# A change to a kernel

A Trainium2 kernel in Tile for eight cores. Each change is traced through the code before it is run; then its result is given, and at the end why.

## The inputs

From the reference program:

~~~python
kernel_name = 'mk_conv_preact_d2_conv_nchw64_e97c25'
_drawn_inputs = setup_float32
def setup_float32(seed: int = 0):
    np.random.seed(seed)
    _w = jnp.asarray
    def _rec_inputs():
        import jax
        import jax.numpy as jnp
        _gk = jax.random.key(0)
        x = -0.000125 + 0.9999 * jax.random.normal(jax.random.fold_in(_gk, 1), (8, 64, 256, 256), jnp.float32)
        return x
    x = _rec_inputs()
    def _L0_conv_setup():
        import jax, jax.numpy as jnp
        import numpy as np
        MODES1 = 32
        MODES2 = 32
        def _dct1_last(x):
            ext = jnp.concatenate([x, x[..., -2:0:-1]], axis=-1)
            return jnp.fft.rfft(ext, axis=-1).real.astype(x.dtype)
        def _dct1_2d(x):
            x = _dct1_last(x)
            x = jnp.swapaxes(x, -1, -2)
            x = _dct1_last(x)
            return jnp.swapaxes(x, -1, -2)
        key = jax.random.key(0)
        k1, k2, k3 = jax.random.split(key, 3)
        B, Cin, Cout, H, W = (8, 64, 64, 256, 256)
        scale = 1.0 / (Cin * Cout)
        x = jax.random.normal(k1, (B, Cin, H, W), dtype=jnp.float32)
        weights1 = scale * jax.random.uniform(k2, (Cin, Cout, MODES1, MODES2), dtype=jnp.float32)
        weights2 = scale * jax.random.uniform(k3, (Cin, Cout, MODES1, MODES2), dtype=jnp.float32)
        return {'x': x, 'weights1': weights1, 'weights2': weights2}
    _L0_conv_all = _L0_conv_setup()
    _L0_conv_in = {k: v for k, v in _L0_conv_all.items() if k in ('weights1', 'weights2', )}
    del _L0_conv_all
    def _L1_conv_setup():
        import jax, jax.numpy as jnp
        import numpy as np
        key = jax.random.key(0)
        k1, k2 = jax.random.split(key)
        B, H, W, D, K = (32, 64, 64, 64, 1024)
        x = jax.random.normal(k1, (B, H, W, D), dtype=jnp.float32)
        embeddings = jax.random.normal(k2, (D, K), dtype=jnp.float32) * 0.1
        return {'x': x, 'embeddings': embeddings}
    _L1_conv_all = _L1_conv_setup()
    _L1_conv_in = {k: v for k, v in _L1_conv_all.items() if k in ('embeddings', )}
    del _L1_conv_all
    return {
        "x": x,
        "L0_conv_weights1": _L0_conv_in["weights1"],
        "L0_conv_weights2": _L0_conv_in["weights2"],
        "L1_conv_embeddings": _L1_conv_in["embeddings"],
    }
def setup_float32(seed=0):
    import zlib
    import numpy as np
    out = dict(_drawn_inputs(seed))
    spreads = {}
    factors = {'L1_conv_embeddings': 35.263}
    for name, (base, spread) in spreads.items():
        noise = np.random.default_rng([zlib.crc32(name.encode()), seed]).standard_normal(out[name].shape)
        drawn = base * np.exp(spread * noise) if base else spread * noise
        out[name] = jnp.asarray(drawn.astype(out[name].dtype))
    for name, factor in factors.items():
        out[name] = (out[name] * factor).astype(out[name].dtype)
    return out
def setup_inputs():
    return {k: jnp.asarray(v).astype(jnp.bfloat16) for k, v in setup_float32(0).items()}
~~~

## The kernel

This version passes the check below.

~~~python
import numpy as np
import concourse.bass as bass
from concourse import mybir
from concourse.kernels.custom_comms.mesh import tile_mesh_alltoall_device
DT = mybir.dt
ALU = mybir.AluOpType
ACT = mybir.ActivationFunctionType
GROUPS = [list(range(8))]
NCH = 64
HW = 256
NCODE = 1024
PAIRS = 32
SHARED = [[c, c + 1] for c in range(0, 48, 2)] + [[c] for c in range(48, 64)]
def input_shard_spec():
    return {
        "x": (("core_a", "core_b", "hbm"), None, None, None),
        "L0_conv_weights1": (None, None, ("core_a", "core_b", "hbm"), None),
        "L0_conv_weights2": (None, None, ("core_a", "core_b", "hbm"), None),
    }
def _tables():
    n = np.arange(256)
    wn = np.full(256, 2.0)
    wn[0] = wn[255] = 1.0
    k1 = np.concatenate([np.arange(32), np.arange(224, 256)])
    k2 = np.arange(32)
    c1 = np.cos(np.pi * np.outer(n, k1) / 255.0)
    c2 = np.cos(np.pi * np.outer(n, k2) / 255.0)
    ks = np.arange(64).reshape(2, 32).T.reshape(-1)
    d1 = np.concatenate([(wn[:, None] * c1)[:, ks], (c1 * wn[k1][None, :])[:, ks]], axis=1).reshape(2, 128, 128).transpose(1, 0, 2)
    d2 = np.concatenate([wn[:, None] * c2, c2 * wn[k2][None, :]], axis=1).reshape(2, 128, 64).transpose(1, 0, 2)
    d2o = (c2 * wn[k2][None, :]).T
    kk = np.arange(64) // 2
    k1q = np.where(np.arange(64) % 2 == 0, kk, 224 + kk)
    d1o = np.zeros((128, 2, 256))
    d1o[:64, 0] = d1o[64:, 1] = np.cos(np.pi * np.outer(k1q, n) / 255.0) * wn[k1q][:, None]
    p = np.arange(128)
    fold = (p[:, None] % 64 == np.arange(64)[None, :]) * 1.0
    gmask = ((p[:, None] % 64) // 2 == np.arange(32)[None, :]) * 1.0
    sel = np.zeros((128, 3))
    sel[64, 0] = sel[65, 1] = sel[66, 2] = 1.0
    cf = np.concatenate([fold, gmask, sel], axis=1)
    f16 = [np.ascontiguousarray(a, dtype=np.float16) for a in (d1, d2, d2o, d1o)]
    return f16, np.ascontiguousarray(cf, dtype=np.float32)
def kernel(tc, ins, outs):
    nc = tc.nc
    x, w1, w2, emb = (ins[k] for k in ("x", "L0_conv_weights1", "L0_conv_weights2", "L1_conv_embeddings"))
    out = outs[0]
    f32, f16, bf16 = DT.float32, DT.float16, DT.bfloat16
    ET = mybir.EngineType
    AX = mybir.AxisListType
    tabs, cf_np = _tables()
    c_d1, c_d2, c_d2o, c_d1o = (nc.inline_tensor(t, name=f"c_t{i}") for i, t in enumerate(tabs))
    c_cf = nc.inline_tensor(cf_np, name="c_cf")
    c_id = nc.inline_tensor(np.eye(128, dtype=np.float16), name="c_id")
    first = nc.sync.partition_id() == 0
    table = nc.dram_tensor("code_table", [NCODE, 64], bf16)
    gat = [nc.dram_tensor(f"gat{c}", [128, 8, 512], bf16) for c in range(NCH - 1)]
    tail = [nc.dram_tensor(f"tail{hb}", [128, 8, 256], bf16) for hb in range(2)]
    NPK, NYT = 4, 2
    with (
        tc.sbuf_pool(name="const", bufs=1) as cp,
        tc.sbuf_pool(name="big", bufs=1) as bp,
        tc.manual_schedule(engines={ET.PE, ET.Activation, ET.DVE, ET.Pool}),
    ):
        d1 = cp.tile([128, 2, 128], f16, name="d1")
        d2 = cp.tile([128, 2, 64], f16, name="d2")
        d2o = cp.tile([32, 256], f16, name="d2o")
        d1o = cp.tile([128, 2, 256], f16, name="d1o")
        ident = cp.tile([128, 128], bf16, name="ident")
        cf = cp.tile([128, 99], f32, name="cf")
        fold, gmask, selm = cf[:, 0:64], cf[:, 64:96], cf[:, 96:99]
        ones = cp.tile([128, 128], f32, name="ones")
        embs = cp.tile([64, NCODE], bf16, name="embs")
        rhs = cp.tile([128, NCODE], bf16, name="rhs")
        yT = [cp.tile([128, 4, 2, 128], f16, name=f"yT{i}") for i in range(NYT)]
        sigma = cp.tile([128, 1], f32, name="sigma")
        ms = cp.tile([128, 5], f32, name="ms")
        aff = cp.tile([128, 2, PAIRS], f32, name="aff")
        xs = [bp.tile([128, 8, 2, 256], bf16, name=f"xs{g}") for g in range(8)]
        nc.scalar.dma_start(d1[:], c_d1[:])
        for g in range(8):
            src = x[0, 8 * g:8 * g + 8].rearrange("c (b p) w -> p c b w", p=128)
            for c in range(0, 8, 2):
                nc.sync.dma_start(
                    out=xs[g][:, c:c + 2].rearrange("p c b w -> p (c b) w"),
                    in_=src[:, c:c + 2].rearrange("p c b w -> p (c b) w"))
        nc.gpsimd.dma_start(embs[:], emb[:])
        nc.gpsimd.dma_start(ident[:], c_id[:])
        nc.gpsimd.dma_start(d2[:], c_d2[:])
        nc.gpsimd.dma_start(cf[:], c_cf[:])
        nc.gpsimd.dma_start(d2o[:], c_d2o[:])
        nc.gpsimd.dma_start(d1o[:], c_d1o[:])
        def xc(c):
            return xs[c // 8][:, c % 8]
        pk = [bp.tile([128, NCODE], DT.int32, name=f"pk{i}") for i in range(NPK)]
        Ps = bp.tile([128, 1024], f32, name="Ps")
        Mr = bp.tile([128, 8, 128], bf16, name="Mr")
        nc.vector.memset(ones[:], 1.0)
        nc.scalar.activation(ms[:, 4:5], ones[:, 0:1], ACT.Sqrt)
        with tc.sbuf_pool(name="pro", bufs=1) as pro:
            wts = pro.tile([128, 64, 4, 32], bf16, name="wts")
            wf = pro.tile([128, 128, 64], bf16, name="wf")
            nc.sync.dma_start(wts[0:64].rearrange("p o x y -> p o (x y)"), w1.rearrange("i o x y -> i o (x y)"))
            nc.sync.dma_start(wts[64:128].rearrange("p o x y -> p o (x y)"), w2.rearrange("i o x y -> i o (x y)"))
            e32 = pro.tile([64, NCODE], f32, name="e32")
            v = pro.tile([128, NCODE], f32, name="v")
            mm = pro.tile([128, 4], f32, name="mm")
            hi = pro.tile([128, NCODE], bf16, name="hi")
            mid = pro.tile([128, NCODE], bf16, name="mid")
            lo = pro.tile([128, NCODE], bf16, name="lo")
            tsb = pro.tile([128, 8, 64], bf16, name="tsb")
            nc.gpsimd.memset(rhs[64:128, :], 0.0)
            nc.gpsimd.tensor_tensor(e32[:], embs[:], embs[:], ALU.mult)
            nc.gpsimd.tensor_copy(rhs[0:64, :], embs[:])
            for t in yT:
                nc.gpsimd.memset(t[64:128], 0.0)
            T = pro.tile([128, 2, 128, 64], bf16, name="T")
            Tm = pro.tile([128, NCH, 2], f32, name="Tm")
            ssx = pro.tile([128, PAIRS, 2], f32, name="ssx")
            st = pro.tile([128, 2, PAIRS, 2, 2], f32, name="st")
            jk = [pro.tile([128, 1024], bf16, name=f"jk{i}") for i in range(2)]
            q = slice(64, 67)
            with tc.psum_pool(name="ps1", bufs=4) as pp, tc.psum_pool(name="ps0", bufs=1) as p0:
                esq = p0.tile([128, NCODE], f32, name="esq")
                tps = p0.tile([128, 8, 64], bf16, name="tps")
                for g in range(PAIRS):
                    tp = pp.tile([128, 2, 2, 128], f32, name="tp")
                    for ci in range(2):
                        for wb in range(2):
                            for hb in range(2):
                                nc.tensor.matmul(tp[:, ci, wb], xc(2 * g + ci)[:, hb, 128 * wb:128 * wb + 128], d1[:, hb], start=hb == 0, stop=hb == 1)
                    nc.scalar.copy(T[:, :, :, 2 * g:2 * g + 2], tp[:].rearrange("p c b k -> p b k c"))
                    nc.vector.tensor_copy(Tm[:, 2 * g:2 * g + 2], tp[:, :, :, 64])
                    xg = xs[g // 4][:, 2 * (g % 4):2 * (g % 4) + 2].rearrange("p c b w -> p (c b w)")
                    if g in (8, 12) or (g % 3 == 1 and g < 28):
                        nc.scalar.activation(jk[0][:], xg, ACT.Square, accum_out=ssx[:, g, 1:2])
                    else:
                        nc.vector.scalar_tensor_tensor(jk[1][:], xg, 1.0, xg, ALU.mult, ALU.mult, accum_out=ssx[:, g, 1:2])
                    if g == 7:
                        for h in range(2):
                            nc.tensor.matmul(esq[:, 512 * h:512 * h + 512], ones[0:64, :], e32[:, 512 * h:512 * h + 512], start=True, stop=True)
                        for k in range(8):
                            nc.tensor.transpose(tps[:, k], embs[:, 128 * k:128 * k + 128], ident[0:64, 0:64])
                    if g == 8:
                        nc.vector.tensor_reduce(out=mm[:, 0:1], in_=esq[:], axis=AX.X, op=ALU.min)
                        nc.vector.tensor_scalar(mm[:, 2:3], mm[:, 0:1], 0.4375, None, ALU.mult)
                        nc.scalar.copy(tsb[:], tps[:])
                        nc.gpsimd.dma_start(table.rearrange("(k p) d -> p k d", p=128), tsb[:])
                    if g == 10:
                        nc.vector.tensor_scalar(v[q], esq[q], -0.5, mm[q, 2:3], ALU.mult, ALU.add)
                        nc.gpsimd.tensor_copy(hi[q], v[q])
                        nc.gpsimd.tensor_tensor(v[q], v[q], hi[q], ALU.subtract)
                        nc.gpsimd.tensor_copy(mid[q], v[q])
                        nc.gpsimd.tensor_tensor(v[q], v[q], mid[q], ALU.subtract)
                        nc.gpsimd.tensor_copy(lo[q], v[q])
                        nc.gpsimd.tensor_scalar(hi[q], hi[q], selm[q, 0:1], None, ALU.mult)
                        nc.gpsimd.tensor_scalar(mid[q], mid[q], selm[q, 1:2], None, ALU.mult)
                        nc.gpsimd.tensor_scalar(lo[q], lo[q], selm[q, 2:3], None, ALU.mult)
                        nc.gpsimd.tensor_tensor(hi[q], mid[q], hi[q], ALU.add)
                        nc.gpsimd.tensor_tensor(rhs[q, :], lo[q], hi[q], ALU.add)
                    if g == 12:
                        nc.vector.tensor_reduce(out=mm[:, 1:2], in_=esq[:], axis=AX.X, op=ALU.max)
                    if g == 14:
                        nc.scalar.activation(mm[:, 3:4], mm[:, 1:2], ACT.Sqrt)
                    if g == 16:
                        nc.vector.tensor_scalar(mm[:, 3:4], mm[:, 3:4], 363.0 / 60000.0, None, ALU.mult)
                        nc.vector.scalar_tensor_tensor(mm[:, 3:4], mm[:, 1:2], 0.5 / 60000.0, mm[:, 3:4], ALU.mult, ALU.add)
                        nc.vector.tensor_scalar(mm[:, 3:4], mm[:, 3:4], 1.0, None, ALU.max)
                        nc.vector.reciprocal(sigma[:], mm[:, 3:4])
            with tc.psum_pool(name="ps2", bufs=1) as pp:
                Xs = pro.tile([128, 8, 128], bf16, name="Xs")
                Xr = pro.tile([128, 8, 128], bf16, name="Xr")
                Ms = pro.tile([128, 8, 128], bf16, name="Ms")
                def rows(dst, kind, ks):
                    for k in ks:
                        for wb in range(2):
                            cols = T[:, wb, 64 * kind + 2 * k:64 * kind + 2 * k + 2].rearrange("p s c -> p (s c)")
                            nc.tensor.matmul(dst[:, 32 * k:32 * k + 32], cols, d2[:, wb, 32 * kind:32 * kind + 32], start=wb == 0, stop=wb == 1)
                nc.vector.tensor_reduce(out=ssx[:, :, 0], in_=Tm[:].rearrange("p (g j) b -> p g (j b)", j=2), axis=AX.X, op=ALU.add)
                for s in range(2):
                    for j in range(2):
                        nc.vector.tensor_copy(st[:, s, :, j], ssx[:])
                xp = pp.tile([128, 1024], f32, name="xp")
                rows(xp, 0, range(20))
                sps = pp.tile([128, 2], f32, name="sps")
                for k in range(2):
                    nc.tensor.matmul(sps[:, k:k + 1], st[:, :, :, :, k].rearrange("p s g j -> p (s g j)"), ones[:, 0:1], start=True, stop=True)
                rows(xp, 0, range(20, 32))
                nc.vector.tensor_scalar(ms[:, 0:2], sps[:], 1.0 / 131072.0, None, ALU.mult)
                nc.vector.tensor_tensor(ms[:, 2:3], ms[:, 0:1], ms[:, 0:1], ALU.mult)
                nc.vector.tensor_tensor(ms[:, 2:3], ms[:, 1:2], ms[:, 2:3], ALU.subtract)
                nc.vector.tensor_scalar(ms[:, 2:3], ms[:, 2:3], 0.0, 1e-5, ALU.max, ALU.add)
                nc.scalar.activation(ms[:, 3:4], ms[:, 2:3], ACT.Sqrt)
                nc.vector.reciprocal(ms[:, 3:4], ms[:, 3:4])
                nc.vector.scalar_tensor_tensor(xp[0:64, 0:1], ms[0:64, 0:1], -510.0 * 510.0, xp[0:64, 0:1], ALU.mult, ALU.add)
                nc.scalar.activation(Xs[:].rearrange("p r f -> p (r f)"), xp[:], ACT.Identity, scale=ms[:, 3:4])
                tile_mesh_alltoall_device(tc, Xr[:], Xs[:], replica_groups=GROUPS)
                wv = wts[:].rearrange("p o x y -> p (x y) o")
                for t in yT:
                    nc.gpsimd.memset(t[64:67], 1.0)
                    nc.gpsimd.tensor_scalar(t[64:67], t[64:67], sigma[64:67, 0:1], None, ALU.mult)
                for t in pk:
                    nc.gpsimd.iota(t[:], pattern=[[1, NCODE]], base=0, channel_multiplier=0)
                nc.vector.tensor_copy(wf[:, 0:36], wv[:, 0:36])
                nc.scalar.copy(wf[:, 72:98], wv[:, 72:98])
                nc.vector.tensor_copy(wf[:, 36:72], wv[:, 36:72])
                nc.scalar.copy(wf[:, 98:128], wv[:, 98:128])
                pm = pp.tile([128, 1024], f32, name="pm")
                rows(pm, 1, range(32))
                nc.scalar.copy(Ps[:], pm[:])
                mp = pp.tile([128, 128, 8], f32, name="mp")
                for f in [*range(0, 36), *range(72, 98), *range(36, 72), *range(98, 128)]:
                    for s in range(2):
                        q = slice(64 * s, 64 * s + 64)
                        nc.tensor.matmul(mp[q, f], wf[q, f], Xr[q, :, f], start=True, stop=True)
                nc.scalar.copy(Ms[:, 0:4], mp[:, :, 0:4].rearrange("p f b -> p b f"))
                nc.vector.tensor_copy(Ms[:, 4:8], mp[:, :, 4:8].rearrange("p f b -> p b f"))
                tile_mesh_alltoall_device(tc, Mr[:], Ms[:], replica_groups=GROUPS)
        with (
            tc.sbuf_pool(name="late", bufs=1) as lp,
            tc.psum_pool(name="psS", bufs=3) as ppS,
            tc.psum_pool(name="psY", bufs=1) as ppY,
            tc.sbuf_pool(name="vq", bufs=4) as vq,
            tc.collective(replica_groups=GROUPS, shared_outs=[g[:] for g in gat + tail], sems=len(SHARED) + 1) as cc,
        ):
            MT = lp.tile([32, 32, 128], bf16, name="MT")
            V = lp.tile([128, PAIRS, 256], bf16, name="V")
            mrf = Mr[:].rearrange("p r f -> p (r f)")
            M3 = mrf.rearrange("p (k j) -> p k j", j=32)
            me = lp.tile([128, 32, 34], f32, name="me")
            sm = lp.tile([128, 8], f32, name="sm")
            eo = lp.tile([128, 2, 34], f32, name="eo")
            wb2 = lp.tile([128, 2, 128], f32, name="wb2")
            junk = lp.tile([128, 1024], f32, name="junk")
            jun2 = lp.tile([128, 32, 34], f32, name="jun2")
            sv = lp.tile([128, 2, PAIRS], f32, name="sv")
            h = slice(0, 64)
            inv = 1.0 / 131072.0
            r510 = 510.0 ** 0.5
            r2 = 2.0 ** 0.5
            nc.gpsimd.tensor_copy(me[:, :, 1:32], M3[:, :, 1:32])
            nc.gpsimd.tensor_scalar(me[:, :, 0], M3[:, :, 0], 1.0 / r2, None, ALU.mult)
            nc.vector.tensor_reduce(out=me[:, :, 32:34], in_=M3.rearrange("p k (j t) -> p k t j", t=2), axis=AX.X, op=ALU.add)
            nc.vector.scalar_tensor_tensor(me[:, :, 32], M3[:, :, 0], -0.5, me[:, :, 32], ALU.mult, ALU.add)
            nc.vector.tensor_scalar(me[:, :, 32:34], me[:, :, 32:34], 2.0 / r510, None, ALU.mult)
            nc.vector.tensor_reduce(out=eo[:], in_=me[:].rearrange("p (k t) j -> p t j k", t=2), axis=AX.X, op=ALU.add)
            for s, kk in ((0, 0), (1, 31)):
                q = slice(64 * s, 64 * s + 64)
                nc.vector.scalar_tensor_tensor(eo[q, s], me[q, kk], -0.5, eo[q, s], ALU.mult, ALU.add)
            eop = ppY.tile([64, 2, 34], f32, name="eop", tag="yp")
            for k8 in range(4):
                mt = ppS.tile([32, 8, 128], bf16, name="mt", tag="S")
                for k in range(8):
                    kk = 8 * k8 + k
                    nc.tensor.transpose(mt[:, k], mrf[:, 32 * kk:32 * kk + 32], ident[:])
                if k8 == 3:
                    nc.tensor.matmul(eop[:].rearrange("p a b -> p (a b)"), fold, eo[:].rearrange("p a b -> p (a b)"), start=True, stop=True)
                    nc.scalar.activation(jun2[:], me[:], ACT.Square, accum_out=sm[:, 1:2])
                    nc.scalar.activation(jun2[h, 0:2], eop[:], ACT.Square, accum_out=sm[h, 3:4])
                nc.scalar.copy(MT[:, 8 * k8:8 * k8 + 8], mt[:])
            nc.vector.scalar_tensor_tensor(junk[:], mrf, 1.0, Ps[:], ALU.mult, ALU.mult, accum_out=sm[:, 0:1])
            for s, kk in ((0, 0), (1, 31)):
                q = slice(64 * s, 64 * s + 64)
                nc.vector.scalar_tensor_tensor(junk[q, 0:34], me[q, kk], 1.0, me[q, kk], ALU.mult, ALU.mult, accum_out=sm[q, 2:3])
            nc.vector.memset(sm[:, 4:5], 0.0)
            nc.vector.tensor_scalar(sm[:, 5:6], sm[:, 0:1], 2.0 * inv, None, ALU.mult)
            nc.vector.scalar_tensor_tensor(sm[:, 5:6], sm[:, 2:3], -510.0 * 255.0 * inv, sm[:, 5:6], ALU.mult, ALU.add)
            nc.vector.scalar_tensor_tensor(sm[h, 5:6], ms[h, 1:2], 0.5, sm[h, 5:6], ALU.mult, ALU.add)
            nc.vector.tensor_scalar(sm[h, 4:5], ms[h, 0:1], 0.5, None, ALU.mult)
            nc.vector.scalar_tensor_tensor(sm[h, 4:5], me[h, 0, 32:33], 255.0 * r510 * inv, sm[h, 4:5], ALU.mult, ALU.add)
            nc.vector.scalar_tensor_tensor(sm[h, 4:5], me[h, 0, 0:1], 255.0 * 255.0 * r2 * inv, sm[h, 4:5], ALU.mult, ALU.add)
            nc.vector.scalar_tensor_tensor(sm[h, 4:5], eop[:, 0, 32:33], 2.0 * r510 * inv, sm[h, 4:5], ALU.mult, ALU.add)
            nc.vector.scalar_tensor_tensor(sm[h, 4:5], eop[:, 0, 0:1], 2.0 * 255.0 * r2 * inv, sm[h, 4:5], ALU.mult, ALU.add)
            nc.vector.scalar_tensor_tensor(sm[:, 5:6], sm[:, 1:2], 510.0 * 510.0 * inv, sm[:, 5:6], ALU.mult, ALU.add)
            nc.vector.scalar_tensor_tensor(sm[h, 5:6], sm[h, 3:4], 4.0 * 510.0 * inv, sm[h, 5:6], ALU.mult, ALU.add)
            mtv = MT[:].rearrange("k q (s o) -> k (q s) o", s=2)
            def inverse_rows(j4):
                vp = ppS.tile([128, 4, 256], f32, name="vp", tag="S")
                for jj in range(4):
                    for c2 in range(2):
                        nc.tensor.matmul(vp[64 * c2:64 * c2 + 64, jj], mtv[:, :, 8 * j4 + 2 * jj + c2], d2o[:], start=True, stop=True)
                nc.scalar.copy(V[:, 4 * j4:4 * j4 + 4], vp[:])
            inverse_rows(0)
            tot = ppY.tile([128, 2, PAIRS], f32, name="tot", tag="yp")
            for k in range(2):
                nc.vector.tensor_scalar(wb2[:, k], ones[:], sm[:, 4 + k:5 + k], None, ALU.mult)
                nc.tensor.matmul(tot[:, k], wb2[:, k], gmask, start=True, stop=True)
            nc.vector.tensor_copy(sv[:], tot[:])
            nc.vector.tensor_tensor(aff[:, 0], sv[:, 0], sv[:, 0], ALU.mult)
            nc.vector.tensor_tensor(aff[:, 0], sv[:, 1], aff[:, 0], ALU.subtract)
            nc.vector.tensor_scalar(aff[:, 0], aff[:, 0], 0.0, 1e-5, ALU.max, ALU.add)
            nc.scalar.activation(aff[:, 1], aff[:, 0], ACT.Sqrt)
            nc.vector.reciprocal(aff[:, 0], aff[:, 1])
            nc.vector.tensor_scalar(aff[:, 0], aff[:, 0], sigma[:, 0:1], None, ALU.mult)
            nc.vector.scalar_tensor_tensor(aff[:, 1], sv[:, 0], -1.0, aff[:, 0], ALU.mult, ALU.mult)
            slots = {}
            def at(u, fn, *args):
                slots.setdefault(u, []).append((fn, args))
            def conv_natural(dst, c, last):
                for hb in range(2):
                    nc.tensor.matmul(dst[:, hb], d1o[:, c % 2, 128 * hb:128 * hb + 128], V[:, c // 2], start=True, stop=False)
                    nc.tensor.matmul(dst[:, hb], ident[:], xc(c)[:, hb], start=False, stop=last is None)
                    if last is not None:
                        nc.tensor.matmul(dst[:, hb], ident[:], last[:, hb], start=False, stop=True)
            live = {}
            def tok_pe(c):
                yp = live["yp", c] = ppY.tile([64, 4, 256], f32, name="yp")
                for wq in range(4):
                    nc.tensor.matmul(yp[:, wq], V[:, c // 2, 64 * wq:64 * wq + 64], d1o[:, c % 2], start=True, stop=False)
                    for hb in range(2):
                        nc.tensor.matmul(yp[:, wq, 128 * hb:128 * hb + 128], xc(c)[:, hb, 64 * wq:64 * wq + 64], ident[:], start=False, stop=hb == 1)
            def tok_act(c):
                nc.scalar.activation(yT[c % NYT][0:64].rearrange("d a b h -> d (a b h)"), live.pop(("yp", c))[:].rearrange("d a h -> d (a h)"), ACT.Identity, scale=aff[0:64, 0, c // 2:c // 2 + 1], bias=aff[0:64, 1, c // 2:c // 2 + 1])
            def score(c, t):
                hb, wq = t // 4, t % 4
                if t == 0:
                    live["mx", c] = vq.tile([128, 2, 4, 8], f32, name="mx")
                    live["gt", c] = vq.tile([128, 2, 4, 64], bf16, name="gt")
                    live["ix", c] = vq.tile([128, 2, 4], DT.uint32, name="ix")
                S = ppS.tile([128, NCODE], f32, name="S")
                for h in range(2):
                    nc.tensor.matmul(S[:, 512 * h:512 * h + 512], yT[c % NYT][:, wq, hb], rhs[:, 512 * h:512 * h + 512], start=True, stop=True)
                p = pk[(8 * c + t) % NPK]
                nc.scalar.copy(p[:].bitcast(f16)[:, 1::2], S[:])
                live["last"] = nc.vector.max(live["mx", c][:, hb, wq], p[:].bitcast(f32)).ins
            def gather(c, hb, wqs):
                mx, ix, gt = (live[k, c] for k in ("mx", "ix", "gt"))
                a, b = wqs[0], wqs[-1] + 1
                d = nc.gpsimd.tensor_copy(ix[:, hb, a:b], mx[:, hb, a:b].rearrange("p a e -> p (a e)").bitcast(DT.uint16)[:, 0::16])
                if c == NCH - 1:
                    live["last"] = d.ins
                for wq in wqs:
                    nc.gpsimd.indirect_dma_start(
                        out=gt[:, hb, wq], out_offset=None, in_=table[:],
                        in_offset=bass.IndirectOffsetOnAxis(ap=ix[:, hb, wq:wq + 1], axis=0))
            def out_pe(c, hbs):
                if hbs[0] == 0:
                    live["ob", c] = vq.tile([128, 2, 256], bf16, name="ob")
                on = live["on", c] = ppY.tile([128, 2, 256], f32, name="on", tag="yp")
                gt = live["gt", c][:].rearrange("p b q d -> p b (q d)")
                for hb in hbs:
                    nc.tensor.matmul(on[:, hb], d1o[:, c % 2, 128 * hb:128 * hb + 128], V[:, c // 2], start=True, stop=False)
                    nc.tensor.matmul(on[:, hb], ident[:], xc(c)[:, hb], start=False, stop=False)
                    nc.tensor.matmul(on[:, hb], ident[:], gt[:, hb], start=False, stop=True)
            def out_act(c, hbs):
                a, b = hbs[0], hbs[-1] + 1
                nc.scalar.copy(live["ob", c][:, a:b], live.pop(("on", c))[:, a:b])
            pending = []
            def send(c, hbs):
                ob = live["ob", c][:].rearrange("p b w -> p (b w)")
                k = next(i for i, g in enumerate(SHARED) if c in g)
                if c == NCH - 1:
                    hb, k = hbs[0], k + hbs[0]
                    n = cc.remote_dma_broadcast_einops(tail[hb][:], ob[:, 256 * hb:256 * hb + 256], remote_sem=cc.sems[k], repeat="R P F -> S P R F")
                    cc.wait_inc(cc.sems[k], n, acquire=[tail[hb][:]])
                    return
                pending.append(cc.remote_dma_broadcast_einops(gat[c][:], ob, remote_sem=cc.sems[k], repeat="R P F -> S P R F"))
                if c == SHARED[k][-1]:
                    cc.wait_inc(cc.sems[k], sum(pending), acquire=[gat[i][:] for i in SHARED[k]])
                    pending.clear()
            paced = mybir.DependencyInfo(mybir.DependencyClass.Sync, mybir.DependencyReason.DATA)
            def store(c, hb, g):
                r = slice(4 * g, 4 * g + 4)
                src = tail[hb][:, r] if c == NCH - 1 else gat[c][:, r, 256 * hb:256 * hb + 256]
                d = nc.sync.dma_start(out=out[r, c, 128 * hb:128 * hb + 128].rearrange("r p w -> p r w"), in_=src, cond=first)
                tc.add_manual_dep(d.ins, live["last"].name, paced, reason="spread the stores over the loop")
            for c in range(NCH):
                u = 8 * c
                early = 4 if c == 1 else 0
                at(u - 8 + early, tok_pe, c)
                at(u - 7 + early, tok_act, c)
                for t in range(8):
                    at(u + t, score, c, t)
                n = 4 if c < NCH - 3 else 2
                for t in range(0, 8, n):
                    at(u + t + n + 3, gather, c, t // 4, range(t % 4, t % 4 + n))
                if c < NCH - 1:
                    o = min(u + 19, 8 * NCH)
                    at(o, out_pe, c, (0, 1))
                    at(o + (o == u + 19), out_act, c, (0, 1))
                    at(min(u + 21, 8 * NCH), send, c, (0, 1))
                    lag = 32 if len(next(g for g in SHARED if c in g)) == 2 and c % 2 == 0 else 24
                    for i in range(4):
                        at(u + lag + (2 * i if c < NCH - 6 else i - 2) if c < NCH - 3 else 8 * NCH + 16 * (c - NCH + 3), store, c, i // 2, i % 2)
                else:
                    for hb in range(2):
                        at(u + 10 + 3 * hb, out_pe, c, (hb,))
                        at(u + 10 + 3 * hb, out_act, c, (hb,))
                        at(u + 12 + 2 * hb, send, c, (hb,))
                        for g in range(2):
                            at(u + 40, store, c, hb, g)
            for j4 in range(1, 8):
                at(24 * j4 - 19, inverse_rows, j4)
            for u in sorted(slots):
                for fn, args in sorted(slots[u], key=lambda e: e[0] is not score):
                    fn(*args)
~~~

## The check

Each version is built for the chip and then run in the instruction-level simulator with its race detector on. The run must end, and the outputs must be finite and agree with the reference within bounds. A version can fail by a data race, a semaphore race, a deadlock, NaN or inf, wrong values, a read of memory that it has not written, or a refusal by the build. The simulator fills memory that was never written with NaN and refuses most reads of bytes that still belong to an earlier tile. Tile gives a tile its slot at its first write; tiles of one tag take their slots in the order in which the code first writes them, while other ready work may be reordered; a deadlock over slots is found when the kernel is built.

## Change 1, to the kernel above

~~~diff
--- before.py
+++ after.py
@@ -36,9 +36,7 @@
     p = np.arange(128)
     fold = (p[:, None] % 64 == np.arange(64)[None, :]) * 1.0
     gmask = ((p[:, None] % 64) // 2 == np.arange(32)[None, :]) * 1.0
-    sel = np.zeros((128, 3))
-    sel[64, 0] = sel[65, 1] = sel[66, 2] = 1.0
-    cf = np.concatenate([fold, gmask, sel], axis=1)
+    cf = np.concatenate([fold, gmask], axis=1)
     f16 = [np.ascontiguousarray(a, dtype=np.float16) for a in (d1, d2, d2o, d1o)]
     return f16, np.ascontiguousarray(cf, dtype=np.float32)
 def kernel(tc, ins, outs):
@@ -56,7 +54,7 @@
     table = nc.dram_tensor("code_table", [NCODE, 64], bf16)
     gat = [nc.dram_tensor(f"gat{c}", [128, 8, 512], bf16) for c in range(NCH - 1)]
     tail = [nc.dram_tensor(f"tail{hb}", [128, 8, 256], bf16) for hb in range(2)]
-    NPK, NYT = 4, 2
+    NPK, NYT, GRAM = 4, 2, 24
     with (
         tc.sbuf_pool(name="const", bufs=1) as cp,
         tc.sbuf_pool(name="big", bufs=1) as bp,
@@ -67,14 +65,16 @@
         d2o = cp.tile([32, 256], f16, name="d2o")
         d1o = cp.tile([128, 2, 256], f16, name="d1o")
         ident = cp.tile([128, 128], bf16, name="ident")
-        cf = cp.tile([128, 99], f32, name="cf")
-        fold, gmask, selm = cf[:, 0:64], cf[:, 64:96], cf[:, 96:99]
+        cf = cp.tile([128, 96], f32, name="cf")
+        fold, gmask = cf[:, 0:64], cf[:, 64:96]
         ones = cp.tile([128, 128], f32, name="ones")
         embs = cp.tile([64, NCODE], bf16, name="embs")
         rhs = cp.tile([128, NCODE], bf16, name="rhs")
         yT = [cp.tile([128, 4, 2, 128], f16, name=f"yT{i}") for i in range(NYT)]
         sigma = cp.tile([128, 1], f32, name="sigma")
         ms = cp.tile([128, 5], f32, name="ms")
+        inv_n = cp.tile([128, 1], f32, name="inv_n")
+        eps = cp.tile([128, 1], f32, name="eps")
         aff = cp.tile([128, 2, PAIRS], f32, name="aff")
         xs = [bp.tile([128, 8, 2, 256], bf16, name=f"xs{g}") for g in range(8)]
         nc.scalar.dma_start(d1[:], c_d1[:])
@@ -96,6 +96,8 @@
         Ps = bp.tile([128, 1024], f32, name="Ps")
         Mr = bp.tile([128, 8, 128], bf16, name="Mr")
         nc.vector.memset(ones[:], 1.0)
+        nc.vector.memset(inv_n[:], 1.0 / 131072.0)
+        nc.vector.memset(eps[:], 1e-5)
         nc.scalar.activation(ms[:, 4:5], ones[:, 0:1], ACT.Sqrt)
         with tc.sbuf_pool(name="pro", bufs=1) as pro:
             wts = pro.tile([128, 64, 4, 32], bf16, name="wts")
@@ -109,30 +111,42 @@
             mid = pro.tile([128, NCODE], bf16, name="mid")
             lo = pro.tile([128, NCODE], bf16, name="lo")
             tsb = pro.tile([128, 8, 64], bf16, name="tsb")
+            Xz = pro.tile([128, 2, 8, 128], bf16, name="Xz")
+            mean = pro.tile([128, 2], f32, name="mean")
             nc.gpsimd.memset(rhs[64:128, :], 0.0)
             nc.gpsimd.tensor_tensor(e32[:], embs[:], embs[:], ALU.mult)
             nc.gpsimd.tensor_copy(rhs[0:64, :], embs[:])
             for t in yT:
                 nc.gpsimd.memset(t[64:128], 0.0)
+                nc.gpsimd.memset(t[64:67], 1.0)
+            nc.gpsimd.memset(Xz[:], 0.0)
+            for t in pk:
+                nc.gpsimd.iota(t[:], pattern=[[1, NCODE]], base=0, channel_multiplier=0)
             T = pro.tile([128, 2, 128, 64], bf16, name="T")
             Tm = pro.tile([128, NCH, 2], f32, name="Tm")
             ssx = pro.tile([128, PAIRS, 2], f32, name="ssx")
-            st = pro.tile([128, 2, PAIRS, 2, 2], f32, name="st")
             jk = [pro.tile([128, 1024], bf16, name=f"jk{i}") for i in range(2)]
             q = slice(64, 67)
             with tc.psum_pool(name="ps1", bufs=4) as pp, tc.psum_pool(name="ps0", bufs=1) as p0:
                 esq = p0.tile([128, NCODE], f32, name="esq")
                 tps = p0.tile([128, 8, 64], bf16, name="tps")
+                gram = p0.tile([128, 4, 128], f32, name="gram")
                 for g in range(PAIRS):
                     tp = pp.tile([128, 2, 2, 128], f32, name="tp")
+                    by_gram = g >= GRAM
                     for ci in range(2):
                         for wb in range(2):
                             for hb in range(2):
-                                nc.tensor.matmul(tp[:, ci, wb], xc(2 * g + ci)[:, hb, 128 * wb:128 * wb + 128], d1[:, hb], start=hb == 0, stop=hb == 1)
+                                xb = xc(2 * g + ci)[:, hb, 128 * wb:128 * wb + 128]
+                                nc.tensor.matmul(tp[:, ci, wb], xb, d1[:, hb], start=hb == 0, stop=hb == 1)
+                                if by_gram:
+                                    nc.tensor.matmul(gram[:, g % 4], xb, xb, start=ci + wb + hb == 0, stop=ci + wb + hb == 3)
                     nc.scalar.copy(T[:, :, :, 2 * g:2 * g + 2], tp[:].rearrange("p c b k -> p b k c"))
                     nc.vector.tensor_copy(Tm[:, 2 * g:2 * g + 2], tp[:, :, :, 64])
                     xg = xs[g // 4][:, 2 * (g % 4):2 * (g % 4) + 2].rearrange("p c b w -> p (c b w)")
-                    if g in (8, 12) or (g % 3 == 1 and g < 28):
+                    if by_gram:
+                        nc.vector.scalar_tensor_tensor(jk[1][:, 0:128], gram[:, g % 4], 1.0, ident[:], ALU.mult, ALU.mult, accum_out=ssx[:, g, 1:2])
+                    elif g in (8, 12) or g % 3 == 1:
                         nc.scalar.activation(jk[0][:], xg, ACT.Square, accum_out=ssx[:, g, 1:2])
                     else:
                         nc.vector.scalar_tensor_tensor(jk[1][:], xg, 1.0, xg, ALU.mult, ALU.mult, accum_out=ssx[:, g, 1:2])
@@ -153,11 +167,8 @@
                         nc.gpsimd.tensor_copy(mid[q], v[q])
                         nc.gpsimd.tensor_tensor(v[q], v[q], mid[q], ALU.subtract)
                         nc.gpsimd.tensor_copy(lo[q], v[q])
-                        nc.gpsimd.tensor_scalar(hi[q], hi[q], selm[q, 0:1], None, ALU.mult)
-                        nc.gpsimd.tensor_scalar(mid[q], mid[q], selm[q, 1:2], None, ALU.mult)
-                        nc.gpsimd.tensor_scalar(lo[q], lo[q], selm[q, 2:3], None, ALU.mult)
-                        nc.gpsimd.tensor_tensor(hi[q], mid[q], hi[q], ALU.add)
-                        nc.gpsimd.tensor_tensor(rhs[q, :], lo[q], hi[q], ALU.add)
+                        for k, part in enumerate((hi, mid, lo)):
+                            nc.gpsimd.dma_start(rhs[64 + k:65 + k], part[64 + k:65 + k])
                     if g == 12:
                         nc.vector.tensor_reduce(out=mm[:, 1:2], in_=esq[:], axis=AX.X, op=ALU.max)
                     if g == 14:
@@ -177,44 +188,41 @@
                             cols = T[:, wb, 64 * kind + 2 * k:64 * kind + 2 * k + 2].rearrange("p s c -> p (s c)")
                             nc.tensor.matmul(dst[:, 32 * k:32 * k + 32], cols, d2[:, wb, 32 * kind:32 * kind + 32], start=wb == 0, stop=wb == 1)
                 nc.vector.tensor_reduce(out=ssx[:, :, 0], in_=Tm[:].rearrange("p (g j) b -> p g (j b)", j=2), axis=AX.X, op=ALU.add)
-                for s in range(2):
-                    for j in range(2):
-                        nc.vector.tensor_copy(st[:, s, :, j], ssx[:])
-                xp = pp.tile([128, 1024], f32, name="xp")
-                rows(xp, 0, range(20))
+                wv = wts[:].rearrange("p o x y -> p (x y) o")
+                xp = pp.tile([128, 1024], f32, name="xp", tag="xp")
+                rows(xp, 0, range(32))
                 sps = pp.tile([128, 2], f32, name="sps")
                 for k in range(2):
-                    nc.tensor.matmul(sps[:, k:k + 1], st[:, :, :, :, k].rearrange("p s g j -> p (s g j)"), ones[:, 0:1], start=True, stop=True)
-                rows(xp, 0, range(20, 32))
-                nc.vector.tensor_scalar(ms[:, 0:2], sps[:], 1.0 / 131072.0, None, ALU.mult)
-                nc.vector.tensor_tensor(ms[:, 2:3], ms[:, 0:1], ms[:, 0:1], ALU.mult)
-                nc.vector.tensor_tensor(ms[:, 2:3], ms[:, 1:2], ms[:, 2:3], ALU.subtract)
-                nc.vector.tensor_scalar(ms[:, 2:3], ms[:, 2:3], 0.0, 1e-5, ALU.max, ALU.add)
-                nc.scalar.activation(ms[:, 3:4], ms[:, 2:3], ACT.Sqrt)
-                nc.vector.reciprocal(ms[:, 3:4], ms[:, 3:4])
+                    own = ssx[:, :, k].unsqueeze(1).unsqueeze(3).broadcast_to([128, 2, PAIRS, 2])
+                    nc.tensor.matmul(sps[:, k:k + 1], own, inv_n[:], start=True, stop=True)
+                nc.scalar.copy(wf[:, 0:24], wv[:, 0:24])
+                nc.vector.tensor_scalar(mean[:, 0:1], sps[:, 0:1], sps[:, 0:1], -1.0, ALU.mult, ALU.mult)
+                nc.vector.tensor_scalar(mean[:, 1:2], sps[:, 1:2], mean[:, 0:1], 0.0, ALU.add, ALU.max)
+                nc.scalar.activation(ms[:, 2:3], mean[:, 1:2], ACT.Sqrt, bias=eps[:])
+                nc.vector.tensor_copy(ms[:, 0:2], sps[:])
                 nc.vector.scalar_tensor_tensor(xp[0:64, 0:1], ms[0:64, 0:1], -510.0 * 510.0, xp[0:64, 0:1], ALU.mult, ALU.add)
-                nc.scalar.activation(Xs[:].rearrange("p r f -> p (r f)"), xp[:], ACT.Identity, scale=ms[:, 3:4])
+                nc.vector.reciprocal(ms[:, 3:4], ms[:, 2:3])
+                xsf = Xs[:].rearrange("p r f -> p (r f)")
+                nc.scalar.activation(xsf[:, 0:576], xp[:, 0:576], ACT.Identity, scale=ms[:, 3:4])
+                nc.vector.tensor_scalar(xsf[:, 576:1024], xp[:, 576:1024], ms[:, 3:4], None, ALU.mult)
                 tile_mesh_alltoall_device(tc, Xr[:], Xs[:], replica_groups=GROUPS)
-                wv = wts[:].rearrange("p o x y -> p (x y) o")
-                for t in yT:
-                    nc.gpsimd.memset(t[64:67], 1.0)
-                    nc.gpsimd.tensor_scalar(t[64:67], t[64:67], sigma[64:67, 0:1], None, ALU.mult)
-                for t in pk:
-                    nc.gpsimd.iota(t[:], pattern=[[1, NCODE]], base=0, channel_multiplier=0)
-                nc.vector.tensor_copy(wf[:, 0:36], wv[:, 0:36])
-                nc.scalar.copy(wf[:, 72:98], wv[:, 72:98])
-                nc.vector.tensor_copy(wf[:, 36:72], wv[:, 36:72])
-                nc.scalar.copy(wf[:, 98:128], wv[:, 98:128])
-                pm = pp.tile([128, 1024], f32, name="pm")
+                nc.vector.tensor_copy(wf[:, 24:60], wv[:, 24:60])
+                nc.scalar.copy(wf[:, 60:92], wv[:, 60:92])
+                for s in range(2):
+                    nc.vector.tensor_copy(Xz[64 * s:64 * s + 64, s], Xr[64 * s:64 * s + 64])
+                nc.vector.tensor_copy(wf[:, 92:128], wv[:, 92:128])
+                pm = pp.tile([128, 1024], f32, name="pm", tag="xp")
                 rows(pm, 1, range(32))
                 nc.scalar.copy(Ps[:], pm[:])
-                mp = pp.tile([128, 128, 8], f32, name="mp")
-                for f in [*range(0, 36), *range(72, 98), *range(36, 72), *range(98, 128)]:
-                    for s in range(2):
-                        q = slice(64 * s, 64 * s + 64)
-                        nc.tensor.matmul(mp[q, f], wf[q, f], Xr[q, :, f], start=True, stop=True)
-                nc.scalar.copy(Ms[:, 0:4], mp[:, :, 0:4].rearrange("p f b -> p b f"))
-                nc.vector.tensor_copy(Ms[:, 4:8], mp[:, :, 4:8].rearrange("p f b -> p b f"))
+                mp = pp.tile([64, 128, 2, 8], f32, name="mp")
+                for half in range(2):
+                    fs = slice(64 * half, 64 * half + 64)
+                    for f in range(64 * half, 64 * half + 64):
+                        nc.tensor.matmul(mp[:, f].rearrange("o s b -> o (s b)"), wf[:, f], Xz[:, :, :, f].rearrange("p s b -> p (s b)"), start=True, stop=True)
+                    nc.scalar.copy(Ms[0:64, :, fs], mp[:, fs, 0].rearrange("o f b -> o b f"))
+                    nc.vector.tensor_copy(Ms[64:128, :, fs], mp[:, fs, 1].rearrange("o f b -> o b f"))
+                for t in yT:
+                    nc.vector.tensor_scalar(t[64:67], t[64:67], sigma[64:67, 0:1], None, ALU.mult)
                 tile_mesh_alltoall_device(tc, Mr[:], Ms[:], replica_groups=GROUPS)
         with (
             tc.sbuf_pool(name="late", bufs=1) as lp,
~~~

### Trace

1. The hunks, in order.
 - `_tables` and `cf`: `sel` goes, and `cf` is [128, 96].
 - `GRAM = 24`; new const tiles `inv_n` and `eps` with memsets; new pro tiles `Xz` and `mean`; `st` goes.
 - Pool prologue: `memset(t[64:67], 1.0)`, the `Xz` memset and the `pk` iotas move here.
 - Pair loop: `gram` in pool `ps0`; for g >= 24 the squares come from the PE.
 - g == 10: three DMAs into `rhs` rows 64, 65 and 66 replace the masked sum.
 - Statistics: a broadcast `own` replaces `st`, and the order of mean, variance and Sqrt changes.
 - `Xs` is written by ScalarE and VectorE; `xp` and `pm` share tag `xp`.
 - `wf` is split anew; `mp` is [64, 128, 2, 8] with K = 128 through `Xz`; `Ms` is filled in halves; sigma scaling moves to VectorE.

2. Constants. `fold` is columns 0:64 and `gmask` 64:96, exactly the new width. `selm` had its only readers in the three removed Pool lines, so no name dangles.

3. PSUM of the first phase: `tp` is 2*2*128*4 = 2048 B, one bank, times 4 buffers. `esq` takes 2 banks, `tps` 1024 B padded to one, `gram` 4*128*4 = 2048 B one. That is 4+2+1+1 = 8 banks, exactly the PSUM. Second phase: `xp`/`pm` 2, `sps` 1, `mp` 128*2*8*4 = 8192 B = 4, giving 7.

4. Does the gram accumulation keep its partial sums? At g = 24 slot 0 gets eight matmuls; `start=ci + wb + hb == 0` holds for the first only, and `== 3` for the last only. Slot 1 starts at g = 25, after slot 0 is complete on the in-order PE. The Trainium skill (PSUM page) says `first_mm` clears bits over the bank and not data, so slot 0's finished values survive. The interleaved `tp` matmuls are in other banks. Slots 24 to 31 give 0,1,2,3,0,1,2,3.

5. Is the bank shared unsafely? VectorE reads slot 0 of `gram` while the PE wants slot 1 of the same bank. Both are one tile, and Tile serializes same-bank accesses of two engines within a tensor. PE g+1 waits on VectorE g, which waits on PE g and on nothing of PE g+1: no cycle.

6. Value: the matmul of `xb` with itself gives a sum over h of x[h,w]x[h,w']. Its diagonal, over ci, wb and hb, holds all squares of the pair, folded by w mod 128. `scalar_tensor_tensor(... gram, 1.0, ident ...)` sums the row into `ssx[:, g, 1:2]`. Only the total over partitions is used later, so this agrees with the old row sums. One operand is from PSUM, `ident` from SBUF. `ident` was loaded by DMA long before g = 24.

7. Every `ssx[:, g, 1]` has a writer: 0..23 through ScalarE or VectorE, 24..31 through gram. Column 0 comes from the reduce of `Tm` ahead of the PE reads.

8. The `rhs` rows. Old row 64 was hi, row 65 mid, row 66 lo, by the masks. The DMAs copy `part[64 + k:65 + k]` to the same rows, bf16 to bf16. `hi[q]`, `mid[q]` and `lo[q]` are written for rows 64:67 first, and `rhs[64:128]` was zeroed before; Tile orders each by tile access. Later pool reuse of `hi` waits on the DMA as a reader.

9. Moved Pool work. `t[64:67]` is set after the zeroing of `t[64:128]`, with tracked overlap. `pk` and `Xz` have no earlier writers. The scaling `t[64:67] * sigma` now stands on VectorE after `Ms`; `sigma` is written at g = 16. Scores read `yT` only in the main loop, so the finished rows arrive first.

10. Is `own` legal and correct? `ssx[:, :, k]` is [128, 32]; unsqueezed and broadcast it is [128, 2, 32, 2] with steps 0, 2, 0, so 128 columns ordered s, g, j, the order of the old `st`. That is a partition dim and three free dims, within the 4-D layout the skill's SBUF page describes. A read may repeat elements. Whether the builder takes a three-free-dim stationary operand unmerged is not printed; this remains a small residual doubt.

11. Statistics. `inv_n` is 2^-17, exact. `mean[:, 0] = sps0 * sps0 * -1`; `mean[:, 1] = max(sps1 - mean^2, 0)`; Sqrt takes bias `eps` = 1e-5, so `ms[:, 2]` is the standard deviation and `ms[:, 3]` its reciprocal. Is a PSUM tensor plus a PSUM pointer scalar one input too many? The skill's PSUM page says pointer scalars do not count towards the one-tensor limit. Later code reads `ms[:, 0]` and `ms[:, 1]`, still mean and mean square.

12. `xp` split. ScalarE reads 0:576, VectorE 576:1024; both touch the second bank (512:1024). Same tile, so the two are serialized and no collision arises. Together they cover all 1024 columns of `Xs`. The DC correction on `xp[0:64, 0:1]` precedes both on VectorE and through a dependency to ScalarE.

13. Does tag `xp` deadlock? `pm` is first written by the PE after `rows(xp...)` and `sps`. Its slot waits for the ScalarE and VectorE reads of `xp`. Those need `sps`, already issued ahead on the PE, and ScalarE's `wf[:, 0:24]` copy, which needs only the `wts` DMA on the sync queue. `Ps` copies `pm` after. No loop.

14. `wf`: 0:24, 24:60, 60:92, 92:128 cover 0..127. VectorE waits for `Xr` before its last copy; the first exchange depends on `Xs`, already issued on both engines. The collective's body is not printed, and no printed line makes it depend on that later copy.

15. The mode product. `Xz` is zero except slot s on partitions 64s to 64s+63. `Xz[:, :, :, f]` has steps 1024 and 128 with 8 in the inner dim, so "(s b)" merges to 16 columns. Output [64, 16] sums 128 rows, of which only half s contributes: the old product. First f = 0, middle f = 64 opening the third bank, last f = 127; 32 f per bank, none straddles. Zeros come from the Pool memset, so no NaN enters the product.

16. `Ms`: `mp[:, fs, 0]` goes to partitions 0:64 and `mp[:, fs, 1]` from partitions 0:64 to 64:128. The skill's VectorE page treats input and output start quadrants separately, so a 64-row shift by start partition is expressible. All of `Ms` is written over two halves before the exchange.

17. SBUF: growth is 4096 B for `Xz` plus small tiles, less 1024 B for `st`; the printed const, big and pro tiles come near 192 KiB, clear of about 208 KiB.

18. Weighing: no fault followed from any step. The riskiest new access is the `gram` bank, written by the PE while VectorE reads a neighbouring slot; it closes by the one-tile bank ordering and by `start=ci + wb + hb == 0`. The broadcast stationary operand is the leading residual doubt, a build refusal if any. The forecast is a pass.

Verdict before the run: it passes the check (chance of passing: 84 in 100).

### Result

The version was refused by the build.

~~~text
AssertionError: matmul: the stationary operand (lhsT) lowers to [[64, 128], [0, 2], [2, 32], [0, 2]], which must be a [K, M] pattern with exactly one free dimension (got 4 dims including the partition dim); slice or rearrange lhsT so its free dims merge (the compiler back end: "RHS AP can only have one free dimension")
~~~

## Trying a fix

Step 10 left this as a residual doubt, not a finding. The message says the stationary operand of a `matmul` must be [K, M] with one free dimension, and it got [[64, 128], [0, 2], [2, 32], [0, 2]]. These numbers are those of `own`: `ssx` is [128, 32, 2], so a row is 64 elements, g steps by 2 with count 32, and the broadcast s and j step by 0 with count 2. Steps 0, 2, 0 cannot merge into one run of 128. The change set it off by passing `own` where the old code passed the contiguous `st`. The repair tried here gives the PE 128 materialized columns in the order s, g, j. One broadcast copy per k does so while keeping `own` and `inv_n`. Elsewhere `Xz[:, :, :, f]` has steps 1024 and 128 with inner count 8, which merge; `wf[:, f]` and `xb` are contiguous.

~~~diff
--- before.py
+++ after.py
@@ -126,4 +126,5 @@
             Tm = pro.tile([128, NCH, 2], f32, name="Tm")
             ssx = pro.tile([128, PAIRS, 2], f32, name="ssx")
+            st = pro.tile([128, 2, 2, PAIRS, 2], f32, name="st")
             jk = [pro.tile([128, 1024], bf16, name=f"jk{i}") for i in range(2)]
             q = slice(64, 67)
@@ -195,5 +196,6 @@
                 for k in range(2):
                     own = ssx[:, :, k].unsqueeze(1).unsqueeze(3).broadcast_to([128, 2, PAIRS, 2])
-                    nc.tensor.matmul(sps[:, k:k + 1], own, inv_n[:], start=True, stop=True)
+                    nc.vector.tensor_copy(st[:, k], own)
+                    nc.tensor.matmul(sps[:, k:k + 1], st[:, k].rearrange("p s g j -> p (s g j)"), inv_n[:], start=True, stop=True)
                 nc.scalar.copy(wf[:, 0:24], wv[:, 0:24])
                 nc.vector.tensor_scalar(mean[:, 0:1], sps[:, 0:1], sps[:, 0:1], -1.0, ALU.mult, ALU.mult)
~~~

`st[:, k]` is 128 contiguous fp32 elements, so its three free dims merge to one, in the column order of the original `st`. VectorE reads `own` as three free dims, within a 4-D pattern, and both copies follow the reduce into `ssx`. No new wait cycle appears: the copies do not need the PE's `xp`. SBUF gains 1024 B, to roughly 193 KiB. What remains is a second fault hidden by the build refusal, such as the shared `gram` bank or the partition-shifting `Ms` copy. Chance of passing: 84 in 100.

The patched version passed the check.

The run confirms that the stationary operand was the refused point and that the check passes once `st` supplies it as real columns; the patched version was not run on a chip. The patch cures the fault. It gives up the saving of `st`, which returns with 1024 B per partition and two VectorE copies instead of the original four, and it keeps `inv_n` and the rest of the change.

## Why change 1 failed

The rule comes from the message: the build takes the stationary operand of a plain matmul (one without `perf_mode`, as here) only if its free dims merge into one. A dim of step 0 and count above 1, outside or inside a dim of nonzero step and count above 1, cannot be folded with it. Before the change, `st[:, :, :, :, k]` had steps 128, 4 and 2 with counts 2, 32 and 2. These merge into step 2, count 128, because the duplicates were real copies. So the old operand was one strided dim and not contiguous, as the text before the patch has it; what the build needs is one free dim, not step 1.

On a chip. The build refuses this version, so no program exists and nothing reaches a chip.

The trace in hindsight. Step 10 derived the right steps and then rested on "within the 4-D layout the skill's SBUF page describes". That is the general limit of an operand's encoding, which does not settle what the build accepts as a stationary operand. The step saw the gap, and step 18 named it as the leading doubt, yet the verdict stayed at 84 for a pass.

The printed code gave a hint. The removed `st` block materialised the duplicates, and its operand, like `cols` with `rearrange("p s c -> p (s c)")` and the slice of `mtv`, reduces to one free dim. That is a pattern in the code, not a statement of the rule.

Steps 4, 5, 13, 15 and 17, on the `gram` bank, the tag `xp`, the mode product and the SBUF total, hold on a recount. The patched version keeps those lines, adding only the 1024 B of `st`, and passed the check.

To carry over. When a change gives a matmul a new view as its stationary operand, such as a broadcast in place of a materialised tile, write out its step and count pairs and check that the free dims merge into one. Step-0 dims around a strided dim do not, and the build then refuses the matmul.
